# A change to a kernel

A Trainium2 kernel in raw Bass. Each change is traced through the code before it is run; then its result is given, and at the end why.

## The inputs

From the reference program:

~~~python
kernel_name = 'mk_hybrid_d1_jaxref_r8_3eaab5'
~~~

The reference program's inputs, by name, type and shape:

~~~text
L0_attn_a_x: float32 [16, 256, 128]
L0_attn_a_w_qkv: float32 [384, 128]
L0_attn_a_w_out: float32 [128, 128]
L0_attn_b_ln_gamma: float32 [128]
L0_attn_b_ln_beta: float32 [128]
L0_attn_b_W_qkv: float32 [128, 384]
L0_attn_b_b_qkv: float32 [384]
L0_attn_b_W_proj: float32 [128, 128]
L0_attn_b_b_proj: float32 [128]
L0_ffn_cn_w1: float32 [128, 128]
L0_ffn_cn_b1: float32 [128]
L0_ffn_cn_w2: float32 [128, 64]
L0_ffn_cn_b2: float32 [64]
L0_ffn_cn_w3: float32 [64, 32]
L0_ffn_cn_b3: float32 [32]
L0_ffn_cn_w4: float32 [32, 1]
L0_ffn_cn_b4: float32 [1]
L0_ffn_gc_w1: float32 [128, 64]
L0_ffn_gc_b1: float32 [64]
L0_ffn_gc_w2: float32 [64, 32]
L0_ffn_gc_b2: float32 [32]
L0_ffn_gc_w3: float32 [32, 1]
L0_ffn_gc_b3: float32 [1]
L0_ffn_adaptive_range: float32 [1]
~~~

## The kernel

This version passes the check below. Parts that the changes do not touch are left out, as marked.

~~~python
from contextlib import ExitStack
import numpy as np
import concourse.bass as bass
from concourse import mybir
from concourse.alu_op_type import AluOpType as ALU
ACT = mybir.ActivationFunctionType
F32 = mybir.dt.float32
F32R = mybir.dt.float32r
BF16 = mybir.dt.bfloat16
AX = mybir.AxisListType.X
NB, T, D = 16, 256, 128
P = 128
NT = NB * T // P
H, DH = 16, 8
G, HG = 4, 4
GW = HG * DH
SL = 3 * GW
VB = 48
EPS = 1e-5
NEG = -1e30
CH = 512
NCH = NB * T // CH
CYCLES = 3
SIGNS = (1.0, -1.0, 1.0)
def wait(eng, sem, value):
    if isinstance(value, int) and value <= 0:
        return
    eng.wait_ge(sem, value)
def over_batches(eng, body):
    for b in (0, 1):
        body(b, b % 2, b, 2)
    with eng.Fori(1, NB // 2 - 1) as it:
        body(2 * it, 0, 2, 2)
        body(2 * it + 1, 1, 2, 2)
    for b in (NB - 2, NB - 1):
        body(b, b % 2, 2, NB - 1 - b)
def build(nc, x, w_qkv, w_out, ln_gamma, ln_beta, W_qkv, b_qkv, W_proj, b_proj,
          cn_w1, cn_b1, cn_w2, cn_b2, cn_w3, cn_b3, cn_w4, cn_b4,
          gc_w1, gc_b1, gc_w2, gc_b2, gc_w3, gc_b3, adaptive_range, out):
    with ExitStack() as ctx:
        def sb(name, shape, dt=F32):
            return ctx.enter_context(nc.sbuf_tensor(name, shape, dt))
        S = {}
        S["X"] = sb("X", [P, NT, D])
# ... lines 45 to 50 left out
        S["head_rows"] = sb("head_rows", [P, HG])
        S["max_row"] = sb("max_row", [P, HG])
        for ph in "ab":
            S["wqkh" + ph] = sb("wqkh" + ph, [P, 2, G, SL], F32R)
            S["wqkl" + ph] = sb("wqkl" + ph, [P, 2, G, SL], F32R)
            S["wv" + ph] = sb("wv" + ph, [P, D])
            S["wo" + ph] = sb("wo" + ph, [P, D])
# ... lines 58 to 71 left out
        S["cb4"] = sb("cb4", [P, 1])
        S["g1"] = sb("g1", [P, D // 2])
        S["g2"] = sb("g2", [D // 2, D // 4])
        S["g3"] = sb("g3", [D // 4, P])
        S["g3c"] = sb("g3c", [D // 4, 1])
        S["gb1"] = sb("gb1", [D // 2, 1])
# ... lines 78 to 82 left out
        S["loaded"] = ctx.enter_context(nc.semaphore("loaded"))
        S["wb"] = sb("wb_in", [P, 3 * D])
        later = [
            (S["wb"][:], W_qkv), (S["gamma"][:], ln_gamma.unsqueeze(1)), (S["beta"][:], ln_beta.unsqueeze(1)),
            (S["bproj"][:], b_proj.partition_broadcast(P)),
            (S["w1"][:], cn_w1), (S["w2"][:], cn_w2), (S["g1"][:], gc_w1), (S["g2"][:], gc_w2),
            (S["cb1"][:], cn_b1.unsqueeze(1)), (S["gb1"][:], gc_b1.unsqueeze(1)), (S["gb2"][:], gc_b2.unsqueeze(1)),
            (S["g3c"][:], gc_w3), (S["cb4"][:], cn_b4.partition_broadcast(P)),
            (S["gb3"][:], gc_b3.partition_broadcast(P)), (S["ar"][:], adaptive_range.partition_broadcast(P)),
# ... lines 92 to 97 left out
        for n in range(2):
            later.append((S["cb2"][64 * n:64 * n + 64, :], cn_b2.unsqueeze(1)))
        for n in range(4):
            later.append((S["cb3"][32 * n:32 * n + 32, :], cn_b3.unsqueeze(1)))
            later.append((S["w4c"][32 * n:32 * n + 32, :], cn_w4))
        for n in range(3):
            later.append((S["bqk"][GW * n:GW * n + GW, :, :], b_qkv[0:2 * D].rearrange("(n g r) -> r n g", n=2, g=G)))
        for h in range(H):
            g, i = h // HG, h % HG
            r = 64 * (g // 2) + 16 * i + 8 * (g % 2)
            later.append((S["wob"][r:r + 8, :], W_proj[8 * h:8 * h + 8, :]))
# ... lines 109 to 111 left out
        attention(nc, S, "a")
        feed_forward(nc, S, "f", None)
        attention(nc, S, "b")
        feed_forward(nc, S, "s", out)
def slots(v):
    return v.rearrange("p (g r) -> p g r", r=GW).unsqueeze(2).broadcast_to([v.shape[0], G, 3, GW])
def in_slots(w):
    return w.rearrange("p g (s r) -> p g s r", s=3)
def setup(nc, S, x, w_qkv, w_out):
    with ExitStack() as ctx:
        wa = ctx.enter_context(nc.sbuf_tensor("set_wa", [P, 3, D], F32))
        woa = ctx.enter_context(nc.sbuf_tensor("set_woa", [P, D], F32))
        woap = ctx.enter_context(nc.sbuf_tensor("woap", [P, D], F32))
        band = ctx.enter_context(nc.sbuf_tensor("band", [P, HG, 4], F32))
        mask = ctx.enter_context(nc.sbuf_tensor("mask", [P, 2, P], F32))
        ps = ctx.enter_context(nc.psum_tensor("ps_setup", [P, 4, 512], F32))
        def sem(name):
            return ctx.enter_context(nc.semaphore("set_" + name))
# ... lines 130 to 133 left out
        X = S["X"]
        tiles = x.rearrange("b (t p) d -> p (b t) d", p=P)
        @block.sync
        def _(sp):
            for n in range(4):
                sp.dma_start(X[:, 8 * n:8 * n + 8, :], tiles[:, 8 * n:8 * n + 8, :]).then_inc(x_in, 16)
            sp.wait_ge(x_in, 64)
        @block.gpsimd
        def _(pool):
            g = nc.gpsimd
            g.memset(S["ident"][:], 0.0)
            g.memset(mask[:], 0.0)
# ... lines 146 to 156 left out
            g.affine_select(out=S["max_row"][:], in_=S["max_row"][:], compare_op=ALU.not_equal, fill=1.0,
                            base=-SL, pattern=[[-DH, HG]], channel_multiplier=1)
            g.affine_select(out=band[:], in_=band[:], compare_op=ALU.is_ge, fill=0.0,
                            base=0, pattern=[[-DH, HG], [-GW, 4]], channel_multiplier=1)
            g.affine_select(out=S["blocks"][:], in_=S["blocks"][:], compare_op=ALU.is_ge, fill=0.0,
                            base=0, pattern=[[-GW, 4]], channel_multiplier=1).then_inc(shaped, 1)
            pool.wait_ge(shaped, 2)
            g.affine_select(out=band[:], in_=band[:], compare_op=ALU.is_ge, fill=0.0,
                            base=DH - 1, pattern=[[DH, HG], [GW, 4]], channel_multiplier=-1)
            g.affine_select(out=S["blocks"][:], in_=S["blocks"][:], compare_op=ALU.is_ge, fill=0.0,
                            base=GW - 1, pattern=[[GW, 4]], channel_multiplier=-1).then_inc(shaped, 1)
            g.memset(S["w3"][:], 0.0)
        @block.scalar
        def _(act):
            act.dma_start(wa[:], w_qkv.rearrange("(t p) c -> p t c", p=P)).then_inc(w_in, 16)
            act.dma_start(woa[:], w_out).then_inc(w_in, 16)
            act.wait_ge(turned, 1)
            for n in range(2):
                last = nc.scalar.activation(in_slots(S["wqkha"][:, n]), slots(ps[:, n, 0:D]), ACT.Identity)
            last.then_inc(high, 1)
        @block.vector
        def _(dve):
            v = nc.vector
            dve.wait_ge(w_in, 32)
            for n in range(2):
                last = v.tensor_copy(woap[:, 64 * n:64 * n + 64].rearrange("p (i w d) -> p i w d", i=HG, w=2),
                                     woa[:, 64 * n:64 * n + 64].rearrange("p (w i d) -> p i w d", w=2, i=HG))
            last.then_inc(permuted, 1)
            dve.wait_ge(shaped, 3)
            v.tensor_reduce(S["head_rows"][:], band[:], AX, ALU.add)
            v.tensor_copy(S["ident_h"][:], S["ident"][:])
            v.tensor_copy(S["causal_qk"][:], mask[:, 0, :].unsqueeze(1).broadcast_to([P, 2, P]))
            v.tensor_copy(S["causal_kq"][:], mask[:, 1, :].unsqueeze(1).broadcast_to([P, 2, P]))
            dve.wait_ge(turned, 2)
            v.tensor_copy(S["wva"][:].rearrange("p (w n r) -> p w n r", w=2, n=2),
# ... lines 192 to 198 left out
        def _(pe):
            pe.wait_ge(w_in, 32)
            pe.wait_ge(shaped, 1)
            for n in range(2):
                last = nc.tensor.transpose(ps[:, n, 0:D], wa[:, n, :], S["ident"][:])
            last.then_inc(turned, 1)
            nc.tensor.transpose(ps[:, 2, 0:D], wa[:, 2, :], S["ident"][:])
            pe.wait_ge(permuted, 1)
            nc.tensor.transpose(ps[:, 3, 0:D], woap[:], S["ident"][:]).then_inc(turned, 1)
def attention(nc, S, ph):
    causal = ph == "a"
    scale = float(np.float32(1) / np.sqrt(DH).astype(np.float32)) if causal else float(DH ** -0.5)
    PW = 384 if causal else 512
    X, ident = S["X"], S["ident"]
    wqkh, wqkl, wv, wo = (S[name + ph] for name in ("wqkh", "wqkl", "wv", "wo"))
    with ExitStack() as ctx:
        def sb(name, shape, dt=F32):
            return ctx.enter_context(nc.sbuf_tensor(name + "_" + ph, shape, dt))
        def sem(name):
            return ctx.enter_context(nc.semaphore(name + "_" + ph))
# ... lines 219 to 227 left out
        xl = sb("xl", [P, 2, T], F32R)
        qk = sb("qk", [P, G, 2, T], F32R)
        km = sb("km", [P, G, HG, T], F32R)
        vx = sb("vx", [P, 2, 2, 2 * HG * VB])
        rmax = sb("rmax", [P, 2, HG, 3])
        mw = sb("mw", [P, 2, 2, P])
        probs = sb("probs", [P, 2, HG, 512])
        os_ = sb("os", [P, 2 * T])
        rec = sb("rec", [P, 4 * 2 * HG])
        y = sb("y", [P, 2, D])
        yT = sb("yT", [P, T])
        ps = ctx.enter_context(nc.psum_tensor("ps_" + ph, [P, 8, 512], F32))
        ST = [ps[:, n, :] for n in range(2)]
        MX = [ps[:, 2 + n, :] for n in range(2)]
        O, GEN, TR, TAIL = (ps[:, n, :] for n in range(4, 8))
        xt, vg, gen, mt, mx, st, pv, ot, yt, pj = (sem(n) for n in (
            "xt_b", "vg_b", "gen_u", "mt_u", "mx_h", "st_h", "pv_u", "ot_b", "yt_b", "pj_b"))
        mrow, hi, kmr2, ex, osb, xnt, ytc = (sem(n) for n in ("mrow_u", "hi_u", "km2_u", "ex_h", "osb_b", "xnt_b", "ytc_b"))
        lo, red, mr, yn, res, vxr, lnr = (sem(n) for n in (
            "lo_u", "red_h", "mr_u", "yn_b", "res_b", "vx_b", "ln_b"))
        ln_step, max_step, rec_step = sem("ln_step"), sem("max_step"), sem("rec_step")
        vepsr, xlr = sem("veps_n"), sem("xl_b")
        xn0r = sem("xn0_b")
        filled, rsq, kmr = sem("filled"), sem("rsqrt_n"), sem("km_u")
        ostats = sb("ostats", [P, 2, 6])
        omv = sb("omv", [P, 2, 2, 2])
        oveps = sb("oveps", [P, 2, 2])
        orstd = sb("orstd", [P, 2, 2])
        ocentred = sb("ocentred", [P, 2, 2, D])
        out_step, ovepsr = sem("out_step"), sem("oveps_b")
        orsq, onr, biased = sem("orsqrt_b"), sem("out_norm_b"), sem("biased_b")
        NORMS = 1 if causal else 2
        REC_STEPS = 1 if causal else 2
        high_w = sem("high_w")
        block = ctx.enter_context(nc.Block())
        LOADED = 16 * len(S["later"])
        if causal:
            @block.sync
            def _(sp):
                for dst, src in S["later"]:
                    sp.dma_start(dst, src).then_inc(S["loaded"], 16)
                sp.wait_ge(S["loaded"], LOADED)
        @block.gpsimd
        def _(pool):
            nc.gpsimd.memset(mw[:], 0.0)
            nc.gpsimd.memset(vx[:], 0.0).then_inc(filled, 1)
            pool.wait_ge(filled, 1)
            for w in range(2):
                ones = vx[:].rearrange("p a t (n e) -> p (a t n) e", e=VB)[:, :, 32 * w + DH:32 * w + DH + 1]
                last = nc.gpsimd.memset(ones, 1.0)
            last.then_inc(filled, 1)
            def norm(b, k):
                n, final = NORMS * b + k, k == NORMS - 1
                pool.wait_ge(vepsr, n + 1)
                nc.gpsimd.tensor_tensor(rstd[:], veps[:], S["minus_half"][:, 0:2], ALU.pow)
                src = xn0[:] if k else X[:, bass.ds(2 * b, 2), :]
                mean = mv[:, :, 0].unsqueeze(2).broadcast_to([P, 2, D])
                nc.gpsimd.tensor_tensor(centred[:], src, mean, ALU.subtract).then_inc(rsq, 1)
                pool.wait_ge(rsq, n + 1)
                if final:
                    wait(pool, xt, b)
                nc.gpsimd.tensor_tensor((xn if final else xn0)[:], centred[:], rstd[:].unsqueeze(2).broadcast_to([P, 2, D]),
                                        ALU.mult).then_inc(lnr if final else xn0r, 1)
            def mask_k(b, g):
                pool.wait_ge(lo, 4 * b + g + 1)
                nc.gpsimd.tensor_tensor(km[0:SL, g, 0:2, :], qk[0:SL, g, 1, :].bitcast(F32).unsqueeze(1).broadcast_to([SL, 2, T]),
                                        S["head_rows"][0:SL, 0:2].unsqueeze(2).broadcast_to([SL, 2, T]),
                                        ALU.mult).then_inc(kmr, 1)
            def add_bias(b):
                t = X[:, bass.ds(2 * b, 2), :]
                nc.gpsimd.tensor_tensor(t, t, S["bproj"][:].unsqueeze(1).broadcast_to([P, 2, D]), ALU.add).then_inc(biased, 1)
            def out_centre(b, par):
                pool.wait_ge(ovepsr, b + 1)
                nc.gpsimd.tensor_tensor(orstd[:, par, :], oveps[:, par, :], S["minus_half"][:, 0:2], ALU.pow)
                mean = omv[:, par, :, 0].unsqueeze(2).broadcast_to([P, 2, D])
                nc.gpsimd.tensor_tensor(ocentred[:, par], X[:, bass.ds(2 * b, 2), :], mean, ALU.subtract).then_inc(orsq, 1)
            def out_scale(b, par):
                nc.gpsimd.tensor_tensor(S["N"][:, bass.ds(2 * b, 2), :], ocentred[:, par],
                                        orstd[:, par, :].unsqueeze(2).broadcast_to([P, 2, D]), ALU.mult).then_inc(onr, 1)
            def batch(b, par, behind, ahead):
                for g in range(G):
                    b3, g3 = b + (g + 3) // G, (g + 3) % G
                    if behind == 2 and g == 2:
                        pool.wait_ge(orsq, b - 1)
                    if ahead or g < 1:
                        mask_k(b3, g3)
                    if behind == 2 and g == 1:
                        out_centre(b - 2, par)
                    if behind == 2 and g == 2:
                        out_scale(b - 2, par)
                    if ahead == 2 and g >= G - 1 - NORMS and g < G - 1:
                        norm(b + 2, g - (G - 1 - NORMS))
                    if ahead == 2 and g == 2 and not causal:
                        add_bias(b + 2)
            for k in range(NORMS):
                norm(0, k)
            for g in range(3):
                mask_k(0, g)
            for k in range(NORMS):
                norm(1, k)
            if not causal:
                add_bias(0)
                add_bias(1)
            over_batches(pool, batch)
            if causal:
                q = nc.gpsimd
                pool.wait_ge(S["loaded"], LOADED)
                q.tensor_scalar(S["w4"][:], S["blocks"][:], S["w4c"][:], None, ALU.mult)
                q.tensor_copy(S["g3"][:], S["g3c"][:].broadcast_to([D // 4, P]))
                for n, sign in enumerate(SIGNS):
                    q.tensor_scalar(S["ar3"][:, n:n + 1], S["ar"][:], 0.3 * sign, None, ALU.mult)
                q.tensor_scalar(S["ar7"][:], S["ar"][:], 0.7, None, ALU.mult)
                q.tensor_scalar(S["cb4"][:], S["cb4"][:], 0.5, None, ALU.mult)
                q.tensor_scalar(S["gb3"][:], S["gb3"][:], 0.5, None, ALU.mult)
                q.tensor_copy(S["wvb"][:].rearrange("p (w n r) -> p w n r", w=2, n=2),
                              S["wb"][:, 2 * D:3 * D].rearrange("p (n w r) -> p w n r", n=2, w=2))
# ... lines 344 to 352 left out
        def _(pe):
            t_ = nc.tensor
            def diagonal(bank):
                return bank.rearrange("p (n a k) -> p n a k", n=2, a=2)[:, :, 0, :]
            def turn_x(b):
                wait(pe, lnr, b + 1)
                wait(pe, res, b - 2)
                wait(pe, vxr, b)
                for t in range(2):
                    last = t_.transpose(TAIL[:, t * P:(t + 1) * P], xn[:, t, :], ident[:])
                last.then_inc(xt, 1)
            def make_v(b, par):
                wait(pe, xnt, b + 1)
                wait(pe, ytc, b - 1)
                for t in range(2):
                    last = t_.matmul(TAIL[:, t * P:(t + 1) * P], xnT[:, par, t * P:(t + 1) * P], wv[:], start=True, stop=True)
                last.then_inc(vg, 1)
            def make_qk(b, par, g):
                u = 4 * b + g
                if g == 0:
                    wait(pe, xlr, b + 1)
                wait(pe, lo, u)
                for n in range(2):
                    part = GEN[0:SL, n * T:(n + 1) * T]
                    t_.matmul(part, wqkh[:, n, g, :], xl[:, par, :], start=True, stop=False)
                    t_.matmul(part, wqkl[:, n, g, :], xh[:, par, :], start=False, stop=False)
                    last = t_.matmul(part, wqkh[:, n, g, :], xh[:, par, :], start=False, stop=True)
                last.then_inc(gen, 1)
            def scores_for_max(b, g, heads):
                u = 4 * b + g
                for i in heads:
                    h = 4 * u + i
                    if i == 0:
                        wait(pe, kmr, u + 1)
                    if i == 2:
                        wait(pe, kmr2, u + 1)
                    wait(pe, red, h - 1)
                    m, kh = MX[i % 2], km[0:SL, g, i, :]
                    if causal:
                        t_.matmul(m[:, 0:P], qk[0:SL, g, 0, 0:P], kh[:, 0:P], start=True, stop=True)
                        t_.matmul(m[:, P:3 * P], qk[0:SL, g, 0, P:T], kh, start=False, stop=True, skip_group_check=True)
                        last = t_.matmul(diagonal(m), S["ident_h"][:], S["causal_qk"][:], start=False, stop=True,
                                         skip_group_check=True)
                    else:
                        for t in range(2):
                            last = t_.matmul(m[:, t * T:(t + 1) * T], qk[0:SL, g, 0, t * P:(t + 1) * P], kh,
                                             start=True, stop=True)
                    last.then_inc(mx, 1)
            def turn_max(b, g):
                u = 4 * b + g
                wait(pe, mr, u + 1)
                wait(pe, mrow, u)
                for t in range(2):
                    last = t_.transpose(TR[:, t * P:(t + 1) * P], mw[:, g % 2, t, :], ident[:])
                last.then_inc(mt, 1)
            def scores(b, g, i):
                h = 16 * b + 4 * g + i
                if i == 0:
                    wait(pe, mrow, 4 * b + g + 1)
                wait(pe, ex, h - 1)
                s, q = ST[i % 2], qk[:, g, 0, :]
                if causal:
                    t_.matmul(s[:, T:3 * P], km[:, g, i, P:T], q[:, P:T], start=True, stop=True)
                    t_.matmul(s[:, 0:T], km[:, g, i, 0:P], q, start=False, stop=True, skip_group_check=True)
                    last = t_.matmul(diagonal(s), S["ident_h"][:], S["causal_kq"][:], start=False, stop=True,
                                     skip_group_check=True)
                else:
                    for c in range(2):
                        last = t_.matmul(s[:, c * T:(c + 1) * T], km[:, g, i, c * P:(c + 1) * P], q, start=True, stop=True)
                last.then_inc(st, 1)
            def times_v(b, par, g):
# ... lines 424 to 428 left out
                for c in range(2):
                    for i in range(HG):
                        skip = P if causal and c else 0
                        col = (n * HG + i) * VB + 16 * w
                        last = t_.matmul(O[32 * i:32 * i + 32, n * T + skip:(n + 1) * T], vx[:, par, c, col:col + 32],
                                         probs[:, g % 2, i, c * T:(c + 1) * T - skip], start=(g == 0 and c == 0),
                                         stop=(g == G - 1 and c == 1), skip_group_check=True)
                last.then_inc(pv, 1)
            def turn_o(b, has_x):
                wait(pe, osb, b + 1)
                wait(pe, res, b)
                if has_x:
                    pe.wait_ge(xnt, b + 3)
                for t in range(2):
                    for n in range(2):
                        last = t_.transpose(TAIL[:, (2 * t + n) * P:(2 * t + n + 1) * P],
                                            os_[:, n * T + t * P:n * T + (t + 1) * P], ident[:])
                last.then_inc(ot, 1)
            def turn_y(b):
                wait(pe, yn, b + 1)
                for t in range(2):
                    last = t_.transpose(TAIL[:, t * P:(t + 1) * P], y[:, t, :], ident[:])
                last.then_inc(yt, 1)
            def project(b, has_v):
                wait(pe, ytc, b + 1)
                if has_v:
                    pe.wait_ge(vxr, b + 3)
                for t in range(2):
                    last = t_.matmul(TAIL[:, t * P:(t + 1) * P], yT[:, t * P:(t + 1) * P], wo[:], start=True, stop=True)
                last.then_inc(pj, 1)
            def batch(b, par, behind, ahead):
                more = ahead > 0
                for g in range(G):
                    (b1, g1), (b2, g2), (b3, g3) = ((b + (g + n) // G, (g + n) % G) for n in (1, 2, 3))
                    if more or g < 1:
                        make_qk(b3, (par + (g + 3) // G) % 2, g3)
                    scores(b, g, 0)
                    scores(b, g, 1)
                    if more and g == 0:
                        turn_x(b + 1)
                    if more or g < 2:
                        scores_for_max(b2, g2, (0, 1))
                    if g:
                        times_v(b, par, g - 1)
                    elif behind:
                        times_v(b - 1, 1 - par, G - 1)
                    if more or g < 3:
                        turn_max(b1, g1)
                    if behind and g == 1:
                        turn_o(b - 1, more)
                    if behind and g == 2:
                        turn_y(b - 1)
                    if more or g < 2:
                        scores_for_max(b2, g2, (2,))
                    scores(b, g, 2)
                    if more or g < 2:
                        scores_for_max(b2, g2, (3,))
                    scores(b, g, 3)
                    if more and g == 2:
                        make_v(b + 1, 1 - par)
                    if behind and g == 3:
                        project(b - 1, more)
            pe.wait_ge(filled, 2)
            turn_x(0)
            make_v(0, 0)
            make_qk(0, 0, 0)
            make_qk(0, 0, 1)
            scores_for_max(0, 0, range(HG))
            turn_max(0, 0)
            make_qk(0, 0, 2)
            scores_for_max(0, 1, range(HG))
            over_batches(pe, batch)
            times_v(NB - 1, 1, G - 1)
            turn_o(NB - 1, False)
            turn_y(NB - 1)
            project(NB - 1, False)
        @block.scalar
        def _(act):
            a = nc.scalar
            def copy_xT(b, par):
                act.wait_ge(xt, b + 1)
                for full in (xnT, xh):
                    if causal:
                        last = a.activation(full[:, par, :], TAIL[:, 0:T], ACT.Identity)
                    else:
                        last = a.activation(full[:, par, :], TAIL[:, 0:T], ACT.Identity, bias=S["beta"][:],
                                            scale=S["gamma"][:])
                last.then_inc(xnt, 1)
            def high_parts(b, g):
                act.wait_ge(gen, 4 * b + g + 1)
                if causal:
                    a.activation(qk[0:SL, g, :, :].rearrange("p n t -> p (n t)"), GEN[0:SL, :], ACT.Identity).then_inc(hi, 1)
                else:
                    for n in range(2):
                        last = a.activation(qk[0:SL, g, n, :], GEN[0:SL, n * T:(n + 1) * T], ACT.Identity,
                                            bias=S["bqk"][0:SL, n, g:g + 1])
                    last.then_inc(hi, 1)
            def mask_k(b, g):
                act.wait_ge(lo, 4 * b + g + 1)
                for i in (2, 3):
                    last = a.activation(km[0:SL, g, i, :], qk[0:SL, g, 1, :].bitcast(F32), ACT.Copy,
                                        scale=S["head_rows"][0:SL, i:i + 1])
                last.then_inc(kmr2, 1)
            def max_row(b, g):
                act.wait_ge(mt, 4 * b + g + 1)
                a.activation(qk[SL:P, g, 0, :], TR[SL:P, 0:T], ACT.Identity).then_inc(mrow, 1)
            def exponentials(b, g, i):
                act.wait_ge(st, 16 * b + 4 * g + i + 1)
                a.activation(probs[:, g % 2, i, 0:PW], ST[i % 2][:, 0:PW], ACT.Exp, scale=scale).then_inc(ex, 1)
            def copy_o(b):
                act.wait_ge(pv, 4 * b + 4)
                wait(act, ot, b)
                a.activation(os_[:], O, ACT.Identity).then_inc(osb, 1)
            def copy_yT(b):
                act.wait_ge(yt, b + 1)
                wait(act, pj, b)
                a.activation(yT[:], TAIL[:, 0:T], ACT.Identity).then_inc(ytc, 1)
            def batch(b, par, behind, ahead):
                more = ahead > 0
                for g in range(G):
                    (b1, g1), (b3, g3) = ((b + (g + n) // G, (g + n) % G) for n in (1, 3))
                    if more or g < 1:
                        high_parts(b3, g3)
                    exponentials(b, g, 0)
                    exponentials(b, g, 1)
                    if more and g == 0:
                        copy_xT(b + 1, 1 - par)
                    if behind and g == 0:
                        copy_o(b - 1)
                    if more or g < 3:
                        max_row(b1, g1)
                    if behind and g == 2:
                        copy_yT(b - 1)
                    exponentials(b, g, 2)
                    exponentials(b, g, 3)
                    if more or g < 1:
                        mask_k(b3, g3)
            copy_xT(0, 0)
            high_parts(0, 0)
# ... lines 568 to 574 left out
            copy_o(NB - 1)
            if causal:
                act.wait_ge(S["loaded"], LOADED)
                for n in range(2):
# ... lines 579 to 582 left out
        def _(dve):
            v = nc.vector
            def source(b, k, t):
                return xn0[:, t, :] if k else X[:, bass.ds(2 * b + t, 1), :].rearrange("p a d -> p (a d)")
            def norm_sums(b, k):
                if k:
                    dve.wait_ge(xn0r, b + 1)
                else:
                    wait(dve, lnr, b)
                for t in range(2):
                    last = v.bn_stats(stats[:, t, :], source(b, k, t))
                last.then_inc(ln_step, 1)
            def norm_moments(b, k):
                for t in range(2):
                    last = v.bn_aggr(mv[:, t, :], stats[:, t, :])
                last.then_inc(ln_step, 1)
                dve.wait_ge(ln_step, 2 * (NORMS * b + k) + 2)
                v.tensor_scalar(veps[:], mv[:, :, 1], EPS, None, ALU.add).then_inc(vepsr, 1)
            def layernorm(b):
                for k in range(NORMS):
                    norm_sums(b, k)
                    dve.wait_ge(ln_step, 2 * (NORMS * b + k) + 1)
                    norm_moments(b, k)
            def copy_v(b, par):
                dve.wait_ge(vg, b + 1)
                for w in range(2):
                    o = vx[:, par, :, :].rearrange("p t (n e) -> p t n e", e=VB)[:, :, :, 32 * w:32 * w + DH]
                    i = TAIL[:, 0:T].rearrange("p (t w n d) -> p t w n d", t=2, w=2, d=DH)[:, :, w]
                    if causal:
                        last = v.tensor_copy(o, i)
                    else:
                        bv = S["bv"][:, 64 * w:64 * w + 64].rearrange("p (n d) -> p n d", d=DH)
                        last = v.tensor_tensor(o, i, bv.unsqueeze(1).broadcast_to([P, 2, 2 * HG, DH]), ALU.add)
                last.then_inc(vxr, 1)
            def low_x(b, par):
                dve.wait_ge(xnt, b + 1)
                v.tensor_tensor(xl[:, par, :], xnT[:, par, :], xh[:, par, :].bitcast(F32), ALU.subtract).then_inc(xlr, 1)
            def low_parts(b, g):
                u = 4 * b + g
                dve.wait_ge(hi, u + 1)
                for n, r in ((0, 2 * GW), (1, GW)):
                    part, full = qk[r:r + GW, g, n, :], GEN[r:r + GW, n * T:(n + 1) * T]
                    if causal:
                        last = v.tensor_tensor(part, full, part.bitcast(F32), ALU.subtract)
                    else:
                        last = v.scalar_tensor_tensor(part, full, S["bqk"][r:r + GW, n, g:g + 1], part.bitcast(F32),
                                                      ALU.add, ALU.subtract)
                last.then_inc(lo, 1)
            def maxima(b, g, heads):
                for i in heads:
                    h = 16 * b + 4 * g + i
                    dve.wait_ge(mx, h + 1)
                    if causal:
                        v.reduce_max(rmax[:, g % 2, i, 0:3], MX[i % 2][:, 0:3 * P].rearrange("p (n k) -> p n k", k=P), AX).then_inc(red, 1)
                    else:
                        v.reduce_max(rmax[:, g % 2, i, 0:2], MX[i % 2].rearrange("p (n k) -> p n k", k=T), AX).then_inc(red, 1)
            def spread_maxima(b, g):
                u, r = 4 * b + g, rmax[:, g % 2]
                dve.wait_ge(red, 4 * u + 4)
                wait(dve, mt, u - 1)
                if causal:
                    v.tensor_tensor(r[:, :, 1], r[:, :, 1], r[:, :, 2], ALU.max).then_inc(max_step, 1)
                    dve.wait_ge(max_step, u + 1)
                o = mw[:, g % 2, :, SL:P].rearrange("p t (i e) -> p t i e", e=DH)[:, :, :, 0]
                v.tensor_scalar(o, r[:, :, 0:2].rearrange("p i t -> p t i"), -1.0, None, ALU.mult).then_inc(mr, 1)
            def normalise(b):
                dve.wait_ge(ot, b + 1)
                n = REC_STEPS * b
                o = TAIL.rearrange("p (n e) -> p n e", e=2 * DH)
                if causal:
                    v.reciprocal(rec[:], o[:, :, DH]).then_inc(rec_step, 1)
                    dve.wait_ge(rec_step, n + 1)
                else:
                    v.tensor_scalar(rec[:], o[:, :, DH], 1e-12, None, ALU.max).then_inc(rec_step, 1)
                    dve.wait_ge(rec_step, n + 1)
                    v.reciprocal(rec[:], rec[:]).then_inc(rec_step, 1)
                    dve.wait_ge(rec_step, n + 2)
                wait(dve, yt, b)
                v.tensor_tensor(y[:].rearrange("p t (n d) -> p (t n) d", d=DH), o[:, :, 0:DH],
                                rec[:].unsqueeze(2).broadcast_to([P, 4 * 2 * HG, DH]), ALU.mult).then_inc(yn, 1)
            def add_residual(b):
                dve.wait_ge(pj, b + 1)
                if not causal:
                    dve.wait_ge(biased, b + 1)
                t = X[:, bass.ds(2 * b, 2), :]
                v.tensor_tensor(t, TAIL[:, 0:T].rearrange("p (t d) -> p t d", t=2), t, ALU.add).then_inc(res, 1)
            def out_sums(b):
                for t in range(2):
                    last = v.bn_stats(ostats[:, t, :], X[:, bass.ds(2 * b + t, 1), :].rearrange("p a d -> p (a d)"))
                last.then_inc(out_step, 1)
            def out_moments(b, par):
                for t in range(2):
                    last = v.bn_aggr(omv[:, par, t, :], ostats[:, t, :])
                last.then_inc(out_step, 1)
                dve.wait_ge(out_step, 2 * b + 2)
                v.tensor_scalar(oveps[:, par, :], omv[:, par, :, 1], EPS, None, ALU.add).then_inc(ovepsr, 1)
            def batch(b, par, behind, ahead):
                more = ahead > 0
                for g in range(G):
                    (b2, g2), (b3, g3) = ((b + (g + n) // G, (g + n) % G) for n in (2, 3))
                    if behind == 2 and g == 0:
                        add_residual(b - 2)
                    if more or g < 2:
                        maxima(b2, g2, (0, 1))
                    if behind == 2 and g == 0:
                        dve.wait_ge(res, b - 1)
                    if more or g < 1:
                        low_parts(b3, g3)
                    if more and g == 0:
                        low_x(b + 1, 1 - par)
                    if behind and g == 1:
                        normalise(b - 1)
                    if more and g == 3:
                        copy_v(b + 1, 1 - par)
                    if behind == 2 and g == 0:
                        out_sums(b - 2)
                        dve.wait_ge(out_step, 2 * b - 3)
                        wait(dve, onr, b - 2)
                    norm = {3 - NORMS: 0, 2: NORMS - 1}.get(g) if ahead == 2 else None
                    if norm is not None:
                        norm_sums(b + 2, norm)
                        dve.wait_ge(ln_step, 2 * (NORMS * (b + 2) + norm) + 1)
                    if more or g < 2:
                        maxima(b2, g2, (2, 3))
                    if behind == 2 and g == 0:
                        out_moments(b - 2, par)
                    if norm is not None:
                        norm_moments(b + 2, norm)
                    if more or g < 2:
                        spread_maxima(b2, g2)
            for g in range(G):
                v.tensor_copy(km[SL:P, g, :, :], S["max_row"][SL:P, :].unsqueeze(2).broadcast_to([P - SL, HG, T]))
            layernorm(0)
            dve.wait_ge(filled, 2)
            low_x(0, 0)
            copy_v(0, 0)
            low_parts(0, 0)
            low_parts(0, 1)
            maxima(0, 0, range(HG))
            spread_maxima(0, 0)
            low_parts(0, 2)
            maxima(0, 1, range(HG))
            spread_maxima(0, 1)
            layernorm(1)
            over_batches(dve, batch)
            add_residual(NB - 2)
            dve.wait_ge(res, NB - 1)
            out_sums(NB - 2)
            normalise(NB - 1)
            dve.wait_ge(out_step, 2 * NB - 3)
            dve.wait_ge(onr, NB - 3)
            out_moments(NB - 2, 0)
            add_residual(NB - 1)
            dve.wait_ge(res, NB)
            out_sums(NB - 1)
            dve.wait_ge(out_step, 2 * NB - 1)
            dve.wait_ge(onr, NB - 2)
            out_moments(NB - 1, 1)
def feed_forward(nc, S, ph, out):
    X, N, ident = S["X"], S["N"], S["ident"]
    TT = CH // P
    HB = NCH // 2
    STEPS = 2 * CYCLES
    with ExitStack() as ctx:
        def sb(name, shape, dt=F32):
            return ctx.enter_context(nc.sbuf_tensor(name + "_" + ph, shape, dt))
        def sem(name):
            return ctx.enter_context(nc.semaphore(name + "_" + ph))
        O1 = sb("O1", [P, NT, D])
        before, after = (N, O1, N), (O1, N, X)
# ... lines 753 to 766 left out
        ps = ctx.enter_context(nc.psum_tensor("ps_" + ph, [P, 8, CH], F32))
# ... lines 768 to 775 left out
        def tiles_of(buffer, k, j):
            n = TT * (HB * (k % 2) + j)
            return buffer[:, n:n + TT, :]
        @block.tensor
        def _(pe):
            m_ = nc.tensor
            def turn(k, j):
                n = HB * k + j
                wait(pe, updated, HB * (k - 2) + j + 1 if k >= 2 else 0)
                wait(pe, copied, n - 1)
                src = tiles_of(before[k // 2], k, j)
                for q in range(TT):
                    last = m_.transpose(TU[n % 2][:, q * P:(q + 1) * P], src[:, q, :], ident[:])
                last.then_inc(turned, 1)
            def gate_layer(blk, layer):
                cols = NB // 2
                if layer == 0:
                    pe.wait_ge(copied, HB * (blk + 1))
                    wait(pe, tha, blk)
                    m_.matmul(H4[0:D // 2, 0:cols], S["g1"][:], sums[:, cols * blk:cols * (blk + 1)], start=True,
                              stop=True).then_inc(gmm, 1)
                elif layer == 1:
                    pe.wait_ge(gact, 3 * blk + 1)
                    m_.matmul(H4[0:D // 4, 0:cols], S["g2"][:], gh1[:], start=True, stop=True).then_inc(gmm, 1)
                else:
                    pe.wait_ge(gact, 3 * blk + 2)
                    m_.matmul(H4[:, 0:cols], S["g3"][:], gh2[:], start=True, stop=True).then_inc(gmm, 1)
            def layer1(k, j):
                n = HB * k + j
                pe.wait_ge(copied, n + 1)
                wait(pe, g1a, n - 1)
                m_.matmul(H1[j % 2], S["w1"][:], oT[:, k % 2, j, :], start=True, stop=True).then_inc(h1m, 1)
            def layer2(k, j):
                n = HB * k + j
                pe.wait_ge(g1a, n + 1)
                if j % 2 == 0:
                    wait(pe, g2a, n // 2 - 1)
                r = 64 * (j % 2)
                m_.matmul(H2[j // 2][r:r + 64, :], S["w2"][:], h1[:, j % 2, :], start=True, stop=True).then_inc(h2m, 1)
            def layer3(k, n):
                pe.wait_ge(g2a, 2 * k + n + 1)
                wait(pe, g3a, k)
                m_.matmul(H3[64 * n:64 * n + 64, :], S["w3"][:], h2[:, n, :], start=True, stop=True).then_inc(h3m, 1)
            def layer4(k):
                pe.wait_ge(g3a, k + 1)
                wait(pe, tha, k)
                if k < 2:
                    pe.wait_ge(gact, 3 * (k + 1))
                for q in range(TT):
                    last = m_.matmul(H4[:, HB * q:HB * (q + 1)], h3[:, q * P:(q + 1) * P], S["w4"][:], start=True, stop=True)
                last.then_inc(h4m, 1)
# ... lines 827 to 857 left out
        def _(act):
            a = nc.scalar
            def copy(k, j):
                n = HB * k + j
                act.wait_ge(turned, n + 1)
                wait(act, h1m, HB * (k - 2) + j + 1 if k >= 2 else 0)
                if k < 2:
                    for m in range(2):
                        last = a.activation(oT[:, k % 2, j, m * T:(m + 1) * T], TU[n % 2][:, m * T:(m + 1) * T],
                                            ACT.Identity, accum_out=sums[:, 2 * n + m:2 * n + m + 1])
                else:
                    last = a.activation(oT[:, k % 2, j, :], TU[n % 2], ACT.Identity)
                last.then_inc(copied, 1)
            def gate_activation(blk, layer):
                cols = NB // 2
                act.wait_ge(gmm, 3 * blk + layer + 1)
                if layer == 0:
                    a.activation(gh1[:], H4[0:D // 2, 0:cols], ACT.Gelu, bias=S["gb1"][:], scale=1.0 / T).then_inc(gact, 1)
                elif layer == 1:
                    a.activation(gh2[:], H4[0:D // 4, 0:cols], ACT.Gelu, bias=S["gb2"][:]).then_inc(gact, 1)
                else:
                    a.activation(gate[:, blk, :], H4[:, 0:cols], ACT.Tanh, bias=S["gb3"][:], scale=0.5).then_inc(gact, 1)
            def gelu1(k, j):
                n = HB * k + j
                act.wait_ge(h1m, n + 1)
                wait(act, h2m, n - 1)
                a.activation(h1[:, j % 2, :], H1[j % 2], ACT.Gelu, bias=S["cb1"][:]).then_inc(g1a, 1)
            def gelu2(k, n):
                act.wait_ge(h2m, HB * k + 2 * n + 2)
                wait(act, h3m, 2 * k + n - 1)
                a.activation(h2[:, n, :], H2[n], ACT.Gelu, bias=S["cb2"][:]).then_inc(g2a, 1)
            def gelu3(k):
                act.wait_ge(h3m, 2 * k + 2)
                wait(act, h4m, k)
                a.activation(h3[:], H3, ACT.Gelu, bias=S["cb3"][:]).then_inc(g3a, 1)
            def tanh(k):
                act.wait_ge(h4m, k + 1)
                wait(act, c_step, k)
                a.activation(th[:], H4[:, 0:TT * HB], ACT.Tanh, bias=S["cb4"][:], scale=0.5).then_inc(tha, 1)
# ... lines 897 to 923 left out
        def _(dve):
            v = nc.vector
            def offsets(blk):
                dve.wait_ge(gact, 3 * (blk + 1))
                v.tensor_scalar(offs[:, blk, :], gate[:, blk, :], S["ar7"][:], 0.1, ALU.mult, ALU.add).then_inc(off_step, 1)
                dve.wait_ge(off_step, blk + 1)
                batch_of = offs[:, blk, :].rearrange("p (j h) -> p h j", h=2).unsqueeze(2).broadcast_to([P, 2, TT // 2, HB])
                for n, sign in enumerate(SIGNS):
                    last = v.tensor_scalar(off[:, blk, :, n].rearrange("p (h l j) -> p h l j", h=2, j=HB), batch_of,
                                           sign, None, ALU.mult)
                last.then_inc(goff, 1)
            def coupling(k):
                dve.wait_ge(tha, k + 1)
                v.tensor_tensor(cm[:], th[:].unsqueeze(2).broadcast_to([P, TT * HB, 3]),
                                S["ar3"][:].unsqueeze(1).broadcast_to([P, TT * HB, 3]), ALU.mult).then_inc(c_step, 1)
                dve.wait_ge(c_step, k + 1)
                if k < 2:
                    dve.wait_ge(goff, k + 1)
                v.tensor_tensor(c[:, k % 2], cm[:], off[:, k % 2], ALU.add).then_inc(cr, 1)
            def update(k, j):
                n = HB * k + j
                src = tiles_of(before[k // 2], k, j)
                cj = c[:, k % 2].rearrange("p (q j) s -> p q j s", j=HB)[:, :, j, :]
                if j == 0:
                    dve.wait_ge(cr, k + 1)
                for half in range(2):
                    this, other = slice(64 * half, 64 * half + 64), slice(64 - 64 * half, 128 - 64 * half)
                    last = v.tensor_tensor(prod[:, j % 2, :, this].rearrange("p q (s r) -> p q s r", s=2),
                                           src[:, :, other].rearrange("p q (s r) -> p q s r", s=2),
                                           cj[:, :, half:half + 2].unsqueeze(3).broadcast_to([P, TT, 2, D // 4]), ALU.mult)
                last.then_inc(prod_step, 1)
            def finish(k, j):
                n = HB * k + j
                dst = tiles_of(after[k // 2], k, j)
                dve.wait_ge(prod_step, n + 1)
                if k // 2 == CYCLES - 1:
                    dve.wait_ge(based, n - HB * (STEPS - 2) + 1)
                    base = dst
                else:
                    base = tiles_of(before[k // 2], k, j)
                v.tensor_tensor(dst, base, prod[:, j % 2], ALU.add).then_inc(updated, 1)
# ... lines 965 to 976 left out
        def _(pool):
            for k in (STEPS - 2, STEPS - 1):
                for j in range(HB):
                    pool.wait_ge(updated, HB * (k - 2) + j + 1)
                    x = tiles_of(X, k, j)
                    nc.gpsimd.tensor_tensor(x, x, tiles_of(before[CYCLES - 1], k, j), ALU.add).then_inc(based, 1)
        if out is not None:
            tiles = out.rearrange("b (t p) d -> p (b t) d", p=P)
            @block.sync
            def _(sp):
                for k in (STEPS - 2, STEPS - 1):
                    for j in range(HB):
                        sp.wait_ge(updated, HB * k + j + 1)
                        sp.dma_start(tiles_of(tiles, k, j), tiles_of(X, k, j)).then_inc(stored, 16)
                sp.wait_ge(stored, 16 * NCH)
INPUTS = ["L0_attn_a_x", "L0_attn_a_w_qkv", "L0_attn_a_w_out", "L0_attn_b_ln_gamma", "L0_attn_b_ln_beta",
# ... lines 993 to 996 left out
def kernel(**inputs):
# ... lines 998 to 1003 left out
    for name in INPUTS:
        a = _np.ascontiguousarray(inputs[name])
        arrays["in_" + name] = a
        args.append(nc.dram_tensor("in_" + name, a.shape, _mybir.dt.from_np(a.dtype), kind="ExternalInput").ap())
    out = nc.dram_tensor("out_x", (NB, T, D), _mybir.dt.float32, kind="ExternalOutput").ap()
# ... lines 1009 to 1012 left out
~~~

## The check

Each version is built for the chip and then run in the instruction-level simulator with its race detector on. The run must end, and the outputs must be finite and agree with the reference within bounds. A version can fail by a data race, a semaphore race, a deadlock, NaN or inf, wrong values, a read of memory that it has not written, or a refusal by the build. The simulator fills memory that was never written with NaN and refuses most reads of bytes that still belong to an earlier tile. The race detector takes semaphore waits and drains, with what follows from them, as order. Queue order serves between TensorE's matmuls and transposes, except in the row-tile case below; on another engine it does not order a compute instruction's write after an earlier compute instruction's read, whatever the distance. It also counts as data races, when nothing orders them, two engines on one PSUM bank and 32-partition quadrant, reads included; two matmuls from different row tiles of one tiling mode into one bank and quadrant; and two Pool instructions in which different Q7 cores both read or both write the same 16 partitions, the cores being counted from each operand's start partition. A wait on an engine's compute instruction covers its earlier compute instructions. Most reads of SBUF or PSUM bytes last written under another tensor's name are refused, padding included.

## Change 1, to the kernel above

~~~diff
--- before.py
+++ after.py
@@ -257,6 +257,7 @@
         out_step, ovepsr = sem("out_step"), sem("oveps_b")
         orsq, onr, biased = sem("orsqrt_b"), sem("out_norm_b"), sem("biased_b")
         NORMS = 1 if causal else 2
+        MH = 2 if causal else 3
         REC_STEPS = 1 if causal else 2
         high_w = sem("high_w")
         block = ctx.enter_context(nc.Block())
@@ -290,8 +291,9 @@
                                         ALU.mult).then_inc(lnr if final else xn0r, 1)
             def mask_k(b, g):
                 pool.wait_ge(lo, 4 * b + g + 1)
-                nc.gpsimd.tensor_tensor(km[0:SL, g, 0:2, :], qk[0:SL, g, 1, :].bitcast(F32).unsqueeze(1).broadcast_to([SL, 2, T]),
-                                        S["head_rows"][0:SL, 0:2].unsqueeze(2).broadcast_to([SL, 2, T]),
+                nc.gpsimd.tensor_tensor(km[0:SL, g, 0:MH, :],
+                                        qk[0:SL, g, 1, :].bitcast(F32).unsqueeze(1).broadcast_to([SL, MH, T]),
+                                        S["head_rows"][0:SL, 0:MH].unsqueeze(2).broadcast_to([SL, MH, T]),
                                         ALU.mult).then_inc(kmr, 1)
             def add_bias(b):
                 t = X[:, bass.ds(2 * b, 2), :]
@@ -384,7 +386,7 @@
                     h = 4 * u + i
                     if i == 0:
                         wait(pe, kmr, u + 1)
-                    if i == 2:
+                    if i == MH:
                         wait(pe, kmr2, u + 1)
                     wait(pe, red, h - 1)
                     m, kh = MX[i % 2], km[0:SL, g, i, :]
@@ -478,6 +480,8 @@
                         turn_o(b - 1, more)
                     if behind and g == 2:
                         turn_y(b - 1)
+                    if behind and g == 3:
+                        project(b - 1, more)
                     if more or g < 2:
                         scores_for_max(b2, g2, (2,))
                     scores(b, g, 2)
@@ -486,8 +490,6 @@
                     scores(b, g, 3)
                     if more and g == 2:
                         make_v(b + 1, 1 - par)
-                    if behind and g == 3:
-                        project(b - 1, more)
             pe.wait_ge(filled, 2)
             turn_x(0)
             make_v(0, 0)
@@ -525,7 +527,7 @@
                     last.then_inc(hi, 1)
             def mask_k(b, g):
                 act.wait_ge(lo, 4 * b + g + 1)
-                for i in (2, 3):
+                for i in range(MH, HG):
                     last = a.activation(km[0:SL, g, i, :], qk[0:SL, g, 1, :].bitcast(F32), ACT.Copy,
                                         scale=S["head_rows"][0:SL, i:i + 1])
                 last.then_inc(kmr2, 1)
@@ -636,13 +638,17 @@
                         v.reduce_max(rmax[:, g % 2, i, 0:3], MX[i % 2][:, 0:3 * P].rearrange("p (n k) -> p n k", k=P), AX).then_inc(red, 1)
                     else:
                         v.reduce_max(rmax[:, g % 2, i, 0:2], MX[i % 2].rearrange("p (n k) -> p n k", k=T), AX).then_inc(red, 1)
+            def join_maxima(b, g):
+                u, r = 4 * b + g, rmax[:, g % 2]
+                dve.wait_ge(red, 4 * u + 4)
+                v.tensor_tensor(r[:, :, 1], r[:, :, 1], r[:, :, 2], ALU.max).then_inc(max_step, 1)
             def spread_maxima(b, g):
                 u, r = 4 * b + g, rmax[:, g % 2]
-                dve.wait_ge(red, 4 * u + 4)
+                if causal:
+                    dve.wait_ge(max_step, u + 1)
+                else:
+                    dve.wait_ge(red, 4 * u + 4)
                 wait(dve, mt, u - 1)
-                if causal:
-                    v.tensor_tensor(r[:, :, 1], r[:, :, 1], r[:, :, 2], ALU.max).then_inc(max_step, 1)
-                    dve.wait_ge(max_step, u + 1)
                 o = mw[:, g % 2, :, SL:P].rearrange("p t (i e) -> p t i e", e=DH)[:, :, :, 0]
                 v.tensor_scalar(o, r[:, :, 0:2].rearrange("p i t -> p t i"), -1.0, None, ALU.mult).then_inc(mr, 1)
             def normalise(b):
@@ -679,37 +685,46 @@
             def batch(b, par, behind, ahead):
                 more = ahead > 0
                 for g in range(G):
-                    (b2, g2), (b3, g3) = ((b + (g + n) // G, (g + n) % G) for n in (2, 3))
-                    if behind == 2 and g == 0:
-                        add_residual(b - 2)
+                    (b1, g1), (b2, g2), (b3, g3) = ((b + (g + n) // G, (g + n) % G) for n in (1, 2, 3))
+                    if more and g == 3:
+                        copy_v(b + 1, 1 - par)
                     if more or g < 2:
-                        maxima(b2, g2, (0, 1))
+                        maxima(b2, g2, (0,))
+                    if not causal and (more or g < 3):
+                        spread_maxima(b1, g1)
                     if behind == 2 and g == 0:
                         dve.wait_ge(res, b - 1)
+                    if more or g < 2:
+                        maxima(b2, g2, (1,))
                     if more or g < 1:
                         low_parts(b3, g3)
                     if more and g == 0:
                         low_x(b + 1, 1 - par)
                     if behind and g == 1:
                         normalise(b - 1)
-                    if more and g == 3:
-                        copy_v(b + 1, 1 - par)
+                    norm = {3 - NORMS: 0, 2: NORMS - 1}.get(g) if ahead == 2 else None
                     if behind == 2 and g == 0:
                         out_sums(b - 2)
+                    if norm is not None:
+                        norm_sums(b + 2, norm)
+                    if more or g < 2:
+                        maxima(b2, g2, (2,))
+                    if behind == 2 and g == 0:
                         dve.wait_ge(out_step, 2 * b - 3)
                         wait(dve, onr, b - 2)
-                    norm = {3 - NORMS: 0, 2: NORMS - 1}.get(g) if ahead == 2 else None
                     if norm is not None:
-                        norm_sums(b + 2, norm)
                         dve.wait_ge(ln_step, 2 * (NORMS * (b + 2) + norm) + 1)
                     if more or g < 2:
-                        maxima(b2, g2, (2, 3))
+                        maxima(b2, g2, (3,))
                     if behind == 2 and g == 0:
                         out_moments(b - 2, par)
                     if norm is not None:
                         norm_moments(b + 2, norm)
-                    if more or g < 2:
+                    if causal and (more or g < 2):
+                        join_maxima(b2, g2)
                         spread_maxima(b2, g2)
+                    if behind and g == 3:
+                        add_residual(b - 1)
             for g in range(G):
                 v.tensor_copy(km[SL:P, g, :, :], S["max_row"][SL:P, :].unsqueeze(2).broadcast_to([P - SL, HG, T]))
             layernorm(0)
@@ -719,13 +734,16 @@
             low_parts(0, 0)
             low_parts(0, 1)
             maxima(0, 0, range(HG))
+            if causal:
+                join_maxima(0, 0)
             spread_maxima(0, 0)
             low_parts(0, 2)
             maxima(0, 1, range(HG))
-            spread_maxima(0, 1)
+            if causal:
+                join_maxima(0, 1)
+                spread_maxima(0, 1)
             layernorm(1)
             over_batches(dve, batch)
-            add_residual(NB - 2)
             dve.wait_ge(res, NB - 1)
             out_sums(NB - 2)
             normalise(NB - 1)
~~~

### Trace

1. Hunks in order.
 - `MH = 2 if causal else 3`: a Python constant.
 - Pool `mask_k`: writes `km[0:SL, g, 0:MH, :]`, reads `qk` and `head_rows`, increments `kmr`.
 - PE `scores_for_max`: the `kmr2` wait moves to `i == MH`.
 - PE `batch`: `project(b - 1, more)` at g=3 moves ahead of heads 2 and 3 (bank TAIL; `ytc`, `vxr`, `pj`).
 - ACT `mask_k`: heads `range(MH, HG)`, increments `kmr2`.
 - DVE: `join_maxima` is split from `spread_maxima` (`rmax`, `mw`, `max_step`, `mr`).
 - DVE `batch`: `copy_v` opens g=3; maxima go one by one; non-causal `spread_maxima(b1, g1)` sits after head 0; the sums move before head 2; `add_residual(b - 1)` closes g=3.
 - DVE prologue and epilogue: non-causal (0,1) loses its spread; `add_residual(NB - 2)` goes.

2. Mask split. Causal is unchanged (0:2 and 2,3). Non-causal: Pool writes heads 0,1,2 and ACT head 3, disjoint columns. Shapes are [96,3,256] on all three operands, all in SBUF and starting at partition 0, so the Q7 cores map alike. `last` is bound, since range(3,4) has one trip. PE waits `kmr` at i=0, which covers 1 and 2, and `kmr2` at i=3, called as `(3,)` or within `range(HG)`. Every head is covered before `scores` reads it.

3. Can Pool overwrite head 2 of `km` slot g while PE still reads it? For unit u+4, Pool waits `lo` u+5. DVE `low_parts` waits `hi`, ACT waits `gen`, and PE's `make_qk` for u+4 is issued in unit u+1, after `scores(b, g, 3)` of unit u. The Trainium skill states that matmuls complete in program order, so the chain closes it. In the other direction, `high_parts` of u+4 overwrites the `qk` that the masks of u read; PE has already waited `kmr` and `kmr2` of u before that `make_qk`.

4. `project` on PE. In batch b, g=3, it waits `ytc` ≥ b and, if `more`, `vxr` ≥ b+2. `ytc` comes from ACT `copy_yT(b - 1)` at g=2, after `turn_y` in PE g=2. `vxr` b+2 is `copy_v(b + 1)`, now the first DVE action of g=3, which waits `vg` b+2 from `make_v(b + 1)` at the end of PE g=2. Is there a cycle through heads 2 and 3? DVE's g=2 work needs only PE's g=2 scores, all issued before `make_v`. DVE g=3 then needs heads 0 and 1 (before `project`) and heads 2 and 3 (after it). No DVE action that `project` needs lies behind maxima 2 or 3 of g=3. No cycle.

5. TAIL order in batch b: `turn_x(b+1)`, `turn_o(b-1)`, `turn_y(b-1)`, `make_v(b+1)`, `project(b-1)`. After `project`, the next writer is `turn_x(b+2)`, waiting `res` ≥ b. `add_residual(b - 1)` makes res = b at the end of DVE g=3. For b=15 there is no `turn_x`; the next writer is `turn_o(15)`, waiting `res` ≥ 15, given by `add_residual(14)`. With `has_v` False at b=15, the last TAIL reader before `project(14)` is `copy_yT(14)`, covered by `ytc` 15. Bank conflicts on TAIL are excluded.

6. Count of `add_residual`: batches 1 to 15 give 0 to 14, and the epilogue gives 15; sixteen in order. The epilogue wait `res` ≥ 15 is met. In batch b the wait `res` ≥ b-1 before `out_sums(b - 2)` was met in batch b-1. For `turn_x(b+1)` at g=0 the need is res ≥ b-1, likewise already made. Non-causal `biased` ≥ b: Pool adds the bias for b-1 in batch b-3 (or its prologue), well ahead. X of b-1 was read by `norm(b - 1)`; `lnr`, `xt`, … , `pj` put the residual behind that read.

7. Non-causal maxima. Prologue: maxima(0,0), spread (mr=1), maxima(0,1) with no spread. PE's prologue waits only mr 1 in `turn_max(0, 0)`. Trip b=0, g=0: PE issues heads 0 and 1 of unit 2, then `turn_max` of unit 1, waiting mr 2. DVE does head 0 of unit 2, then spread of unit 1, waiting `red` ≥ 8, already made. Head 0 needs `mx` 9, issued before `turn_max`. Middle unit u: PE issues heads 0 and 1 of u+2, whose `red` waits look only to unit u+1's maxima; DVE takes head 0, spreads u+1 (`red` ≥ 4u+8), and `turn_max` proceeds. Last: b=15, g=2 spreads unit 63 with no maxima; PE's `turn_max` condition is also g<3. 64 spreads match 64 turns.

8. Does delaying the spread allow a later `reduce_max` to overwrite `rmax` early, queue order on DVE not ordering write after read? Unit u+3 shares the slot of u+1. Its `reduce_max` waits `mx`, whose matmul is issued in PE unit u+1, after `turn_max` of unit u+1 in PE unit u waited for `mr` u+2. That semaphore chain orders the spread's read first. Unit u+2, running around the spread, uses the other slot. For `mw`, spread of v waits `mt` ≥ v-1, so the turn of v-2 is done.

9. Causal join and spread. Join waits `red` 4u+4, writes column 1 and raises `max_step`; spread waits `max_step` u+1, which covers the earlier reductions. The dropped `red` wait is subsumed. Both prologue calls are present, so `max_step` counts 1, 2, and so on with u. `max_step` and `red` are incremented only by DVE, in order, so no foreign increment can satisfy a wait.

10. Moved sums. `out_sums(b - 2)` makes `out_step` 2b-3; the wait now follows maxima 2 and precedes `out_moments`. `onr` ≥ b-2 still precedes the writes of `omv` and `oveps`. `ostats` was last read in `out_moments(b - 3)`, which itself waits `out_step` before ending. `norm_sums(b + 2, 0)` waits `lnr` b+2, from Pool's previous batch. `norm_sums(b + 2, 1)` at g=2 waits `xn0r` b+3 from Pool g=1, which needs `vepsr` from DVE's g=1 end and `ovepsr` from g=0. Does Pool g=1 need anything from DVE g=2? `mask_k` there needs `lo` from DVE g=1 only, so the earlier block is harmless. `ln_step` waits keep their places before `norm_moments`.

11. `copy_v(b + 1)` first in g=3: vx slot 1-par was last read by `times_v(b - 1, …, 3)` at PE g=0, before `make_v`, so `vg` orders it. The hidden body of `times_v` does not alter its place. `low_parts` still follows `hi` and releases `make_qk` through `lo`; only its neighbours changed.

12. Weighing: no unclosed race, cycle or changed arithmetic appears. The riskiest new access is the delayed non-causal spread reading `rmax` and feeding `turn_max`; `wait(pe, mr, u + 1)` in `turn_max`, ahead of the next same-slot scores, closes it. The forecast is that the version passes.

Verdict before the run: it passes the check (chance of passing: 90 in 100).

### Result

The version passed the check.

## Why change 1 passed

A near version failed with a data race:

~~~text
RaceCondition: Single-core race (core 0)
READ(X) without proper synchronization with prior op WRITE(X) which is DVE instruction #1642, but this READ is only synchronized with DVE instructions through #1641.
Prior Instruction I-7135 : DVE TensorTensor wait:S[biased_b_b]>=14 out=[dt.float32@X_set+3328:[[4096, 128], [1, 256]]] in=[dt.float32@ps_b_set+3584:[[4096, 128], [1, 256]], dt.float32@X_set+3328:[[4096, 128], [1, 256]]] op=AluOpType.add  update:S[res_b_b]++1
Current Instruction I-7146 : DVE BNStats out=[dt.float32@ostats_b_set:[[12, 128], [1, 6]]] in=[dt.float32@X_set+3328:[[4096, 128], [1, 128]]] 
~~~

From that version to this one:

~~~diff
--- before.py
+++ after.py
@@ -691,12 +691,10 @@
                     if more or g < 2:
                         maxima(b2, g2, (0,))
-                    if causal and (more or g < 3):
-                        join_maxima(b1, g1)
                     if not causal and (more or g < 3):
                         spread_maxima(b1, g1)
+                    if behind == 2 and g == 0:
+                        dve.wait_ge(res, b - 1)
                     if more or g < 2:
                         maxima(b2, g2, (1,))
-                    if causal and (more or g < 3):
-                        spread_maxima(b1, g1)
                     if more or g < 1:
                         low_parts(b3, g3)
@@ -723,4 +721,7 @@
                     if norm is not None:
                         norm_moments(b + 2, norm)
+                    if causal and (more or g < 2):
+                        join_maxima(b2, g2)
+                        spread_maxima(b2, g2)
                     if behind and g == 3:
                         add_residual(b - 1)
@@ -739,4 +740,7 @@
             low_parts(0, 2)
             maxima(0, 1, range(HG))
+            if causal:
+                join_maxima(0, 1)
+                spread_maxima(0, 1)
             layernorm(1)
             over_batches(dve, batch)
~~~

The place most likely to break is the move of `add_residual(b - 1)` to the end of g=3. `out_sums(b - 2)` in the next batch reads that X on the same engine. The deciding rule comes from the message and the check's terms: the detector wants a wait, and DVE queue order alone does not serve. The Trainium skill says that AWS's compiler likewise treats a same-engine read-after-write as needing a semaphore. `dve.wait_ge(res, b - 1)` keeps it right, since `add_residual(b - 2)` raised `res` to b-1.

The near version lacks that line in `batch`. Its message names `biased_b_b` >= 14 and X+3328 = 26*128, so `add_residual(13)` in batch 14, then `out_sums(13)` in batch 15.

With `more`, `turn_x(b + 1)` waits `res` >= b-1 on PE before the heads whose `mx` DVE waits for, which hides the gap. Batch 15 has no `turn_x`. Head 1 of unit 62 waits only `red` 248, raised by the last `reduce_max` before `add_residual(13)`; that is likely #1641.

The causal phase likely escaped in the near version because its `join_maxima(b1, g1)` and `spread_maxima` stood before `out_sums`, and the wait on `max_step` covers earlier DVE work.

On a chip. No chip run of this version is shown, and a pass in the simulator leaves that open.

The trace in hindsight. Step 6 came nearest: it checks that `res` ≥ b-1 can be met, but not that this wait alone orders `out_sums` in batch 15. Step 12 ranked the delayed spread as riskiest instead; its closing holds.

Step 5 slips: "the next writer is `turn_x(b+2)`, waiting `res` ≥ b". For b=14 there is no `turn_x(16)`; `turn_o(14)` follows, waiting `res` >= 14, so TAIL stays safe.

Step 4 slips: "DVE's g=2 work needs only PE's g=2 scores". `low_parts` also needs `make_qk` through `hi`, and the norms need Pool; no cycle results.

Step 1 slips: "the sums move before head 2". `out_sums` and `norm_sums` stood before heads 2 and 3 already; what moved is their waits on `out_step`, `onr` and `ln_step`, now behind head 2. So step 10's "earlier block" on `xn0r` is not earlier, and the order it relies on is unchanged.

Step 11 leans on the partly left-out `times_v`. The pass settles the doubts about deadlock and `rmax` reuse under the checker.

To carry over. When a DVE write is moved ahead of a later DVE read of the same bytes, check that a wait covers it in the last trip too, where a conditional on another engine (here `turn_x` under `more`) no longer supplies the order.
